# A change to a kernel

A Trainium2 kernel in Tile for eight cores. Each change is traced through the code before it is run; then its result is given, and at the end why.

## The inputs

From the reference program:

~~~python
kernel_name = 'mk_recurrent_d1_jaxref_r8_3e0b0f'
~~~

The reference program's inputs, by name, type and shape, before any split over the cores:

~~~text
L0_attn_x: bfloat16 [8, 512, 128]
L0_attn_Wq: bfloat16 [128, 128]
L0_attn_Wk: bfloat16 [128, 128]
L0_attn_Wv: bfloat16 [128, 128]
L0_attn_Wo: bfloat16 [128, 128]
L0_attn_compressibility: bfloat16 [16, 1, 1]
L0_attn_phase_threshold: bfloat16 [16, 1, 1]
L0_ffn_norm1_w: bfloat16 [128]
L0_ffn_norm2_w: bfloat16 [128]
L0_ffn_wq: bfloat16 [128, 128]
L0_ffn_wk: bfloat16 [128, 128]
L0_ffn_wv: bfloat16 [128, 128]
L0_ffn_wo: bfloat16 [128, 128]
L0_ffn_router_w: bfloat16 [128, 8]
L0_ffn_sh_gate: bfloat16 [128, 256]
L0_ffn_sh_up: bfloat16 [128, 256]
L0_ffn_sh_down: bfloat16 [256, 128]
L0_ffn_e_gate: bfloat16 [8, 128, 256]
L0_ffn_e_up: bfloat16 [8, 128, 256]
L0_ffn_e_down: bfloat16 [8, 256, 128]
~~~

## The kernel

This version passes the check below.

~~~python
import numpy as np
import ml_dtypes
import concourse.bass as bass
import concourse.tile as tile
from concourse import mybir
F32 = mybir.dt.float32
BF = mybir.dt.bfloat16
F16 = mybir.dt.float16
AF = mybir.ActivationFunctionType
OP = mybir.AluOpType
AX = mybir.AxisListType
RSQ8 = 8.0**-0.5
SHIFT = -141.0
LIM_MAX = 127000.0
LIM_MEAN = 1100.0
def input_shard_spec():
    return {"L0_attn_x": (("core_a", "core_b", "hbm"), None, None)}
def _consts():
    p = np.arange(128)
    ident = np.eye(128, dtype=np.float32)
    causal = np.where(p[:, None] <= p[None, :], 0.0, -1e30).astype(np.float32)
    oneB = np.stack([(p % 4 == 3) & (p % 32 < 8), SHIFT * (p % 32 == 3)], axis=1).astype(np.float32)
    maskA = (((p[:, None] % 32) // 16 == np.arange(2)[None, :]) & (p[:, None] % 16 < 8)).astype(np.float32)
    oneA = (((p[:, None] % 32) // 16 == np.arange(2)[None, :]) & (p[:, None] % 16 == 8)).astype(np.float32)
    iota = np.tile(np.arange(8, dtype=np.float32)[None, :], (128, 1))
    selA = np.zeros((16, 2, 128), np.float32)
    for g in range(2):
        for pp in range(128):
            selA[4 * (pp // 32) + 2 * g + (pp % 32) // 16, g, pp] = 1.0
    rowA = np.stack([p % 16 < 8, p % 16 == 8] * 2, axis=1)
    f32 = np.concatenate([oneB, maskA, oneA, iota, rowA, ident], axis=1).astype(np.float32)
    selE = np.zeros((128, 8, 128), np.float32)
    for e in range(8):
        selE[e, e, :] = 1.0
    hsel = (4 * (p // 32) + p % 4)[:, None] == np.arange(16)[None, :]
    bf = np.concatenate([ident, causal, causal, hsel], axis=1)
    b16 = ml_dtypes.bfloat16
    return f32, selA.reshape(16, 256), bf.astype(b16), selE.reshape(128, 1024).astype(b16)
def kernel(tc, ins, outs):
    nc = tc.nc
    out = outs[0]
    cf_np, sA_np, cb_np, sE_np = _consts()
    cf_d = nc.inline_tensor(cf_np, name="consts_f")
    sA_d = nc.inline_tensor(sA_np, name="consts_sa")
    cb_d = nc.inline_tensor(cb_np, name="consts_b")
    sE_d = nc.inline_tensor(sE_np, name="consts_se")
    I = {k[3:]: v[tuple(slice(None) for _ in v.shape)] for k, v in ins.items()}
    with (
        tc.sbuf_pool(name="cst", bufs=1) as cst,
        tc.sbuf_pool(name="wrk", bufs=2) as wrk,
        tc.psum_pool(name="pss", bufs=3) as pss,
        tc.psum_pool(name="psa", bufs=1) as psa,
    ):
        def sb(name, shape, dt=F32):
            return cst.tile(list(shape), dt, name=name)
        def ps2(dt=F32):
            return pss.tile([128, 2, 512 if dt == F32 else 1024], dt, tag="s", name="s")
        def bankof(tag, shape=(128, 512), dt=F32):
            return psa.tile(list(shape), dt, tag=tag, name=tag)
        x = sb("x", [128, 4, 128], BF)
        nc.sync.dma_start(out=x[:], in_=I["attn_x"][0].rearrange("(p t) d -> p t d", t=4))
        cb = sb("cb", cb_np.shape, BF)
        nc.scalar.dma_start(out=cb[:], in_=cb_d[:, :])
        wA = sb("wA", [128, 4, 128], BF)
        small = sb("small", [128, 4], BF)
        nc.scalar.dma_start(out=small[0:16, 2:3], in_=I["attn_compressibility"].rearrange("h a b -> h (a b)"))
        nc.sync.dma_start(out=wA[:, 0, :], in_=I["attn_Wq"][:, :])
        nc.scalar.dma_start(out=small[0:16, 3:4], in_=I["attn_phase_threshold"].rearrange("h a b -> h (a b)"))
        nc.sync.dma_start(out=wA[:, 1, :], in_=I["attn_Wk"][:, :])
        nc.scalar.preload_act_table_set("natural_log_exp_and_others")
        selA = sb("selA", [16, 256])
        nc.sync.dma_start(out=selA[:], in_=sA_d[:, :])
        cf = sb("cf", cf_np.shape)
        nc.sync.dma_start(out=cf[:], in_=cf_d[:, :])
        wB = sb("wB", [128, 4, 128], BF)
        nc.gpsimd.dma_start(out=wA[:, 2, :], in_=I["attn_Wv"][:, :])
        nc.gpsimd.dma_start(out=wB[:, 0, :], in_=I["ffn_wq"][:, :])
        nc.sync.dma_start(out=wB[:, 1, :], in_=I["ffn_wk"][:, :])
        nc.sync.dma_start(out=small[:, 0:1], in_=I["ffn_norm1_w"].unsqueeze(1))
        nc.sync.dma_start(out=wB[:, 2, :], in_=I["ffn_wv"][:, :])
        nc.sync.dma_start(out=wA[:, 3, :], in_=I["attn_Wo"][:, :])
        nc.sync.dma_start(out=wB[:, 3, :], in_=I["ffn_wo"][:, :])
        nc.sync.dma_start(out=small[:, 1:2], in_=I["ffn_norm2_w"].unsqueeze(1))
        rw = sb("rw", [128, 8], BF)
        nc.sync.dma_start(out=rw[:], in_=I["ffn_router_w"][:, :])
        selE = sb("selE", [128, 1024], BF)
        nc.sync.dma_start(out=selE[:], in_=sE_d[:, :])
        gw = sb("gw", [128, 9, 256], BF)
        uw = sb("uw", [128, 9, 256], BF)
        dw = sb("dw", [128, 9, 2, 128], BF)
        nc.sync.dma_start(out=gw[:, 8, :], in_=I["ffn_sh_gate"][:, :])
        nc.sync.dma_start(out=uw[:, 8, :], in_=I["ffn_sh_up"][:, :])
        nc.sync.dma_start(out=dw[:, 8], in_=I["ffn_sh_down"].rearrange("(f p) d -> p f d", p=128))
        oneB, qshift, maskA, oneA, iota = cf[:, 0:1], cf[:, 1:2], cf[:, 2:4], cf[:, 4:6], cf[:, 6:14]
        rowA, identf = cf[:, 14:18], cf[:, 18:146]
        identb, causal, hsel = cb[:, 0:128], cb[:, 128:384], cb[:, 384:400]
        zero = sb("zero", [128, 512], BF)
        nc.gpsimd.memset(zero[:].bitcast(F32), 0.0)
        cT = sb("cT", [128, 256], BF)
        nc.gpsimd.memset(cT[:].bitcast(F32), 0.0)
        mhalf = sb("mhalf", [128, 2])
        nc.gpsimd.memset(mhalf[:], -0.5)
        wqA = sb("wqA", [128, 2, 128], BF)
        wkA = sb("wkA", [128, 2, 128], BF)
        nc.gpsimd.memset(wqA[:].bitcast(F32), 0.0)
        nc.gpsimd.memset(wkA[:].bitcast(F32), 0.0)
        qkB = sb("qkB", [128, 2, 4, 512], BF)
        wqk = sb("wqk", [128, 2, 4, 8, 4], BF)
        vA = sb("vA", [128, 16, 2, 96], BF)
        vB = sb("vB", [128, 16, 2, 96], F16)
        for v in (vA, vB):
            nc.gpsimd.memset(v[:, :, :, 16:48].bitcast(F32), 0.0)
            for mh in range(2):
                nc.gpsimd.memset(v[:, :, mh, :].rearrange("p a (m c) -> p a m c", c=48)[:, :, :, 8:16], 1.0)
        prologue = tc.manual_schedule()
        prologue.__enter__()
        st = sb("st", [128, 4, 6])
        mv = sb("mv", [128, 4, 2])
        for t in range(4):
            nc.vector.bn_stats(st[:, t, :], x[:, t, :])
        for t in range(4):
            nc.vector.bn_aggr(mv[:, t, :], st[:, t, :])
        vv = sb("vv", [128, 2, 4])
        nc.vector.tensor_scalar(vv[:, 0, :], mv[:, :, 1], 1e-5, None, op0=OP.add)
        nc.vector.tensor_scalar(vv[:, 1, :], mv[:, :, 1], 1.0 + 1e-6, 1e-11, op0=OP.mult, op1=OP.add)
        lv, rr, sv = sb("lv", [128, 2, 4]), sb("rr", [128, 2, 4]), sb("sv", [16, 8])
        nc.scalar.activation(lv[:], vv[:], AF.Ln)
        nc.scalar.activation(sv[:, 0:1], small[0:16, 2:3], AF.Abs)
        nc.scalar.activation(rr[:], lv[:], AF.Exp, scale=-0.5)
        nc.scalar.activation(sv[:, 1:2], sv[:, 0:1], AF.Exp, scale=-1.0)
        nc.scalar.activation(sv[:, 2:3], sv[:, 1:2], AF.Ln, bias=1.0)
        rA, rB = rr[:, 0, :], rr[:, 1, :]
        xn = sb("xn", [128, 4, 128], BF)
        hn = sb("hn", [128, 4, 128])
        xn32 = sb("xn32", [128, 4, 128])
        def xn_op(t):
            nc.vector.tensor_scalar(xn[:, t, :], x[:, t, :], mv[:, t, 0:1], rA[:, t : t + 1], op0=OP.subtract, op1=OP.mult)
        xn_op(0)
        xn_op(1)
        nc.vector.tensor_scalar(sv[:, 3:4], small[0:16, 2:3], 0.0, 1e-6, op0=OP.max, op1=OP.add)
        nc.vector.tensor_tensor(sv[:, 4:5], sv[:, 2:3], sv[:, 3:4], op=OP.add)
        xn_op(2)
        nc.vector.reciprocal(sv[:, 5:6], sv[:, 4:5])
        xn_op(3)
        nc.vector.tensor_scalar(sv[:, 6:7], sv[:, 5:6], RSQ8, None, op0=OP.mult)
        nc.vector.scalar_tensor_tensor(sv[:, 7:8], small[0:16, 3:4], -1.0, sv[:, 5:6], op0=OP.mult, op1=OP.mult)
        for t in range(4):
            nc.vector.tensor_scalar(hn[:, t, :], x[:, t, :], mv[:, t, 0:1], rB[:, t : t + 1], op0=OP.subtract, op1=OP.mult)
        idle = bankof("accA")
        def warm(*cols, dst=idle):
            for n in cols:
                nc.tensor.matmul(dst[:, 0:n], lhsT=zero[:, 0:128], rhs=zero[:, 0:n], start=True, stop=True)
        warm(512, 512, 512)
        ptw = ps2(BF)
        for n in range(2):
            warm(*((), (512,))[n])
            nc.tensor.transpose(ptw[:, 0, 128 * n : 128 * n + 128], wA[:, n, :], identb)
        for n, dst in enumerate((wqA, wkA)):
            src = ptw[:, 0, 128 * n : 128 * n + 128].rearrange("p (i g c) -> p g i c", i=4, g=2)
            for g in range(2):
                d = dst[:, g, :].rearrange("p (c s) -> p c s", s=16)[:, :, 0:8]
                nc.scalar.activation(d, src[:, g].rearrange("p i (b d) -> p i b d", b=2), AF.Copy)
        pxt = ps2(BF)
        for t in range(4):
            warm(*((512, 512), (), (512,), (128,))[t])
            nc.tensor.transpose(pxt[:, 0, 128 * t : 128 * t + 128], xn[:, t, :], identb)
        xT = sb("xT", [128, 512], BF)
        nc.scalar.activation(xT[:].rearrange("c (p t) -> c t p", t=4), pxt[:, 0, 0:512].rearrange("c (t p) -> c t p", t=4), AF.Copy)
        psc = ps2()
        for g in range(2):
            nc.tensor.matmul(psc[:, 0, 2 * g : 2 * g + 2], lhsT=selA[:, 128 * g : 128 * g + 128], rhs=sv[:, 6:8], start=True, stop=True)
        warm(512, 384)
        sbA = sb("sbA", [128, 4])
        nc.vector.tensor_tensor(sbA[:], psc[:, 0, 0:4], rowA, op=OP.mult)
        nc.scalar.preload_act_table_set("sigmoid_and_others")
        nrm = sb("nrm", [128, 2])
        nc.gpsimd.tensor_copy(nrm[:, 0:1], small[:, 0:1])
        for n in range(2):
            nc.gpsimd.tensor_copy(wqk[:, n], wB[:, n, :].rearrange("p (i m d) -> p i d m", i=4, m=4))
        nc.gpsimd.tensor_copy(qkB[:, 0].rearrange("p m q -> p (m q)"), qshift.broadcast_to([128, 2048]))
        nc.gpsimd.tensor_copy(qkB[:, 1].rearrange("p m q -> p (m q)"), oneB.broadcast_to([128, 2048]))
        prologue.__exit__(None, None, None)
        qA = sb("qA", [128, 2, 512], BF)
        kA = sb("kA", [128, 4, 512], BF)
        def projA_q(g):
            pq = bankof("accB")[:]
            nc.tensor.matmul(pq, lhsT=wqA[:, g, :], rhs=xT[:], start=True, stop=True)
            nc.vector.tensor_scalar(qA[:, g, :], pq, sbA[:, 2 * g : 2 * g + 1], sbA[:, 2 * g + 1 : 2 * g + 2], op0=OP.mult, op1=OP.add)
        def projA_k(g):
            pk = ps2()[:, 0, :] if g == 0 else bankof("accA")[:]
            nc.tensor.matmul(pk, lhsT=wkA[:, g, :], rhs=xT[:], start=True, stop=True)
            for b in range(2):
                if g == 0:
                    nc.scalar.activation(kA[:, b, :], pk, AF.Identity, bias=oneA[:, b : b + 1], scale=maskA[:, b : b + 1])
                else:
                    nc.vector.tensor_scalar(kA[:, 2 + b, :], pk, maskA[:, b : b + 1], oneA[:, b : b + 1], op0=OP.mult, op1=OP.add)
        wvo = sb("wvo", [128, 2, 128], BF)
        hT = sb("hT", [128, 512], BF)
        hL = sb("hL", [128, 512], BF)
        qk2 = sb("qk2", [128, 2, 2, 512], BF)
        def wv_prep(tag):
            ptv = bankof(tag, (128, 1024), BF)
            for n in range(2):
                nc.tensor.transpose(ptv[:, 128 * n : 128 * n + 128], wA[:, 2 + n, :], identb)
            nc.vector.tensor_copy(wvo[:].rearrange("p n c -> p (n c)"), ptv[:, 0:256])
        def h_prep(tag):
            pht = bankof(tag)
            for t in range(4):
                nc.tensor.transpose(pht[:, 128 * t : 128 * t + 128], hn[:, t, :], identf)
            nc.vector.tensor_scalar(hT[:], pht[:], nrm[:, 0:1], None, op0=OP.mult)
            nc.vector.scalar_tensor_tensor(hL[:], pht[:], nrm[:, 0:1], hT[:], op0=OP.mult, op1=OP.subtract)
        def vproj(dst, parts, w, tag):
            pv = bankof(tag)
            for t in range(4):
                for n, lhs in enumerate(parts):
                    nc.tensor.matmul(pv[:, 128 * t : 128 * t + 128], lhsT=lhs[:, 128 * t : 128 * t + 128], rhs=w, start=n == 0, stop=n == len(parts) - 1)
            src = pv[:].rearrange("p (a h m c) -> p a h m c", a=16, h=2, m=2)
            for mh in range(2):
                d = dst[:, :, mh, :].rearrange("p a (m c) -> p a m c", c=48)[:, :, :, 0:8]
                nc.vector.tensor_copy(d, src[:, :, mh])
        def projB(n, tag):
            pq = bankof(tag)
            w = wqk[:, n].rearrange("p i d m -> p (i d m)")
            nc.tensor.matmul(pq[:], lhsT=w, rhs=hT[:], start=True, stop=False)
            nc.tensor.matmul(pq[:], lhsT=w, rhs=hL[:], start=False, stop=True)
            if n == 0:
                nc.vector.tensor_copy(qk2[:, n, 0, :], pq[:])
            else:
                nc.vector.tensor_scalar(qk2[:, n, 0, :], pq[:], 1.0, 0.0, op0=OP.mult, op1=OP.add, accum_out=gd[:, 0:1])
            nc.gpsimd.tensor_tensor(sq[:, n, :], qk2[:, n, 0, :], qk2[:, n, 0, :], op=OP.mult)
            nc.vector.tensor_tensor(qk2[:, n, 1, :], pq[:], qk2[:, n, 0, :], op=OP.subtract)
            scr = tc.dram_tile([2, 128, 512], BF, name=f"scr{n}")
            nc.sync.dma_start(out=scr.rearrange("a p q -> p a q"), in_=qk2[:, n])
            scrs[n] = scr
        scrs = {}
        def spread():
            for n in range(2):
                for r, part in enumerate(((0, 0, 1), (0, 1, 0))[n]):
                    dst = qkB[:].rearrange("(j r) n m q -> j r n (m q)", r=4)[:, r, n]
                    nc.sync.dma_start(out=dst, in_=scrs[n][part].rearrange("(j m) q -> j (m q)", m=4))
        def expert_loads():
            for h in range(2):
                es = slice(4 * h, 4 * h + 4)
                nc.sync.dma_start(out=gw[:, es, :], in_=I["ffn_e_gate"][es].rearrange("e d f -> d e f"))
                nc.sync.dma_start(out=uw[:, es, :], in_=I["ffn_e_up"][es].rearrange("e d f -> d e f"))
                nc.sync.dma_start(
                    out=dw[:, es].rearrange("p e f d -> p (e f) d"),
                    in_=I["ffn_e_down"][es].rearrange("e (f p) d -> p (e f) d", p=128),
                )
        sq = sb("sq", [128, 2, 512], BF)
        gd = sb("gd", [128, 1])
        km = sb("km", [128, 1], BF)
        gh = sb("gh", [16, 8])
        flag = sb("flag", [1, 1], mybir.dt.int32)
        def guard_norms(n):
            if n == 0:
                nc.vector.scalar_tensor_tensor(km[:], gd[:], 512.0**-2, gd[:], op0=OP.mult, op1=OP.mult)
            pn = bankof(("accB", "accA")[n])
            nc.tensor.matmul(pn[0:16, :], lhsT=hsel, rhs=sq[:, n, :], start=True, stop=True)
            nc.vector.reduce_max(gh[:, n : n + 1], pn[0:16], axis=AX.X)
        def guard_sums():
            pm = bankof("accB")
            nc.tensor.matmul(pm[0:16, 0:1], lhsT=hsel, rhs=km[:], start=True, stop=True)
            nc.vector.scalar_tensor_tensor(gh[:, 2:3], pm[0:16, 0:1], LIM_MAX / LIM_MEAN, gh[:, 1:2], op0=OP.mult, op1=OP.max)
            nc.vector.tensor_tensor(gh[:, 3:4], gh[:, 2:3], gh[:, 0:1], op=OP.mult)
            nc.vector.tensor_scalar(gh[:, 4:5], gh[:, 3:4], LIM_MAX, None, op0=OP.is_gt)
        def guard_flag():
            pf = bankof("accB")
            nc.tensor.matmul(pf[0:1, 0:1], lhsT=gh[:, 4:5], rhs=gh[:, 4:5], start=True, stop=True)
            nc.vector.tensor_copy(flag[:], pf[0:1, 0:1])
        def guard():
            eng = (mybir.EngineType.PE, mybir.EngineType.DVE, mybir.EngineType.SP)
            bad = nc.values_load(flag[0:1, 0:1], engines=eng, min_val=0, max_val=16)
            with tc.If(bad > 0):
                Mx = sb("Mx", [128, 4, 4, 4])
                for m in range(4):
                    for qt in range(4):
                        for p in range(2):
                            ps = ps2()
                            for j in range(2):
                                r = slice(32 * (2 * p + j), 32 * (2 * p + j) + 32)
                                nc.tensor.matmul(ps[:, j, :], lhsT=qkB[r, 0, m, 128 * qt : 128 * qt + 128], rhs=qkB[r, 1, m, :], start=True, stop=True)
                            nc.vector.reduce_max(Mx[:, qt, m, 2 * p : 2 * p + 2], ps[:], axis=AX.X)
                Mb = sb("Mb", [128, 2, 4, 16], BF)
                mv_ = Mx[:].rearrange("p t m i -> p t (m i)")
                nc.vector.tensor_scalar(mv_, mv_, -1.0, SHIFT, op0=OP.mult, op1=OP.add)
                nc.vector.tensor_copy(Mb[:, 0], mv_)
                nc.vector.tensor_tensor(Mb[:, 1], mv_, Mb[:, 0], op=OP.subtract)
                Mt = sb("Mt", [16, 2, 512], BF)
                for n in range(2):
                    pt = ps2(BF)
                    for qt in range(4):
                        nc.tensor.transpose(pt[0:16, 0, 128 * qt : 128 * qt + 128], Mb[:, n, qt, :], identb)
                    nc.vector.tensor_copy(Mt[:, n, :], pt[0:16, 0, 0:512])
                for n in range(2):
                    for m in range(4):
                        nc.sync.dma_start(out=qkB[:].rearrange("(i s) n m q -> i s n m q", s=32)[:, 3 + 4 * n, 0, m, :], in_=Mt[4 * m : 4 * m + 4, n, :])
        acc = {}
        def bank(key, tag):
            if key not in acc:
                acc[key] = bankof(tag)
            return acc[key]
        def vsl(v, kt, i, m):
            return v[:, kt * 4 + i, m // 2, 32 * (m % 2) : 32 * (m % 2) + 32]
        def s_B(hf, m, kp, p):
            ps = ps2()
            for k in range(2):
                kt = 2 * kp + k
                for j in range(2):
                    i = 2 * p + j
                    r = slice(32 * i, 32 * i + 32)
                    nc.tensor.matmul(ps[:, j, 256 * k : 256 * k + 256], lhsT=qkB[r, 1, m, 128 * kt : 128 * kt + 128], rhs=qkB[r, 0, m, 256 * hf : 256 * hf + 256], start=True, stop=True)
            return ps
        def act_B(hf, m, kp, p, ps):
            P = wrk.tile([128, 2, 2, 256], BF, tag="PB", name="PB", bufs=5)
            nc.scalar.activation(P[:].rearrange("p a b c -> p (a b c)"), ps[:].rearrange("p a b -> p (a b)"), AF.Exp, scale=RSQ8)
            return P
        def av_B(hf, m, kp, Ps):
            X = bank(("B", hf), "accB")
            for k in range(2):
                kt = 2 * kp + k
                first, last = (m % 2 == 0 and kt == 0), (m % 2 == 1 and kt == 3)
                for i in range(4):
                    nc.tensor.matmul(X[32 * i : 32 * i + 32, 256 * (m // 2) : 256 * (m // 2) + 256], lhsT=vsl(vB, kt, i, m), rhs=Ps[i // 2][:, i % 2, k, :], start=first, stop=last, skip_group_check=True)
        A_N = (512, 512, 256)
        A_D = (128, 256, 128)
        A_P = (((0, 0, 0, 512),), ((3, 0, 384, 128), (1, 128, 128, 384)), ((2, 0, 256, 256),))
        def s_A(m, p, kind):
            ps = ps2()
            for kt, c, q0, nq in A_P[kind]:
                for j in range(2):
                    i = 2 * p + j
                    r = slice(32 * i, 32 * i + 32)
                    nc.tensor.matmul(ps[:, j, c : c + nq], lhsT=kA[r, m, 128 * kt : 128 * kt + 128], rhs=qA[r, m // 2, q0 : q0 + nq], start=c == 0, stop=False, skip_group_check=True)
            nd = A_D[kind]
            for j in range(2):
                nc.tensor.matmul(ps[:, j, 0:nd], lhsT=identb, rhs=causal[:, 0:nd], start=False, stop=True, skip_group_check=True)
            return ps
        def act_A(m, p, kind, ps):
            n = A_N[kind]
            T = wrk.tile([128, 2, 256 if n == 256 else 512], F32, tag=f"T{n}", name="T", bufs=4 if n == 256 else 11)
            nc.scalar.activation(T[:, :, 0:n], ps[:, :, 0:n], AF.Sigmoid, scale=2.0)
            return T
        pool_n = (4, 5, 10, 11, 16, 17, 22, 23)
        def dve_A(m, p, kind, T, pool):
            n = A_N[kind]
            P = wrk.tile([128, 2, 512], BF, tag="PA", name="PA", bufs=11)
            if pool:
                U = wrk.tile([128, 2, 256], F32, tag="U", name="U", bufs=1)
                nc.gpsimd.tensor_tensor(U[:], T[:], T[:], op=OP.mult)
                nc.gpsimd.tensor_tensor(P[:, :, 0:n], U[:], T[:], op=OP.subtract)
            else:
                nc.vector.scalar_tensor_tensor(P[:, :, 0:n], T[:, :, 0:n], -1.0, T[:, :, 0:n], op0=OP.add, op1=OP.mult)
            return P
        def av_A(m, p, kind, P):
            X = bank(("A", m // 2), "accA")
            for kt, c, q0, nq in A_P[kind]:
                first = m % 2 == 0 and kt == 0
                last = m % 2 == 1 and kt == 2
                for j in range(2):
                    i = 2 * p + j
                    nc.tensor.matmul(X[32 * i : 32 * i + 32, q0 : q0 + nq], lhsT=vsl(vA, kt, i, m), rhs=P[:, j, c : c + nq], start=first, stop=last, skip_group_check=True)
        ZA = sb("ZA", [128, 16, 32], F16)
        sA = sb("sA", [128, 512])
        def finish_A(mh):
            X = bank(("A", mh), "accA")
            TX = wrk.tile([128, 16, 2, 16], F32, tag="TX", name="TX", bufs=2)
            nc.vector.transpose(TX[:].rearrange("p a b c -> p (a b c)"), X[:])
            rd = wrk.tile([128, 16, 2], F32, tag="rd", name="rd", bufs=2)
            nc.vector.tensor_scalar(rd[:], TX[:, :, :, 8], -2.5e-7, None, op0=OP.add)
            nc.vector.reciprocal(rd[:], rd[:])
            zz = ZA[:].rearrange("p a (h m d) -> p a h m d", h=2, m=2)[:, :, mh]
            nc.vector.tensor_tensor(zz, TX[:, :, :, 0:8], rd[:].unsqueeze(3).broadcast_to([128, 16, 2, 8]), op=OP.mult)
        ctxA = sb("ctxA", [128, 512], F16)
        def ctx_A():
            nc.vector.transpose(ctxA[:], ZA[:].rearrange("p a b -> p (a b)"))
        def post_A():
            cv = ctxA[:].rearrange("c (p t) -> c t p", t=4)
            pa = bankof("accA")
            for t in range(4):
                nc.tensor.matmul(pa[:, 128 * t : 128 * t + 128], lhsT=cv[:, t, :], rhs=wvo[:, 1, :], start=True, stop=True)
            nc.vector.tensor_copy(sA[:], pa[:])
        X2 = sb("X2", [128, 512])
        h2b = sb("h2b", [128, 512], BF)
        xe = sb("xe", [128, 8, 256], BF)
        cw = sb("cw", [128, 2, 8])
        def chain(hf):
            def pb(dt=F32):
                return bankof(("accA", "accB")[hf], (128, 512) if dt == F32 else (128, 1024), dt)[:]
            def w(name, shape, dt=F32):
                return wrk.tile(list(shape), dt, tag=name, name=name, bufs=2)
            hs = slice(256 * hf, 256 * hf + 256)
            cs = [slice(256 * hf + 128 * t, 256 * hf + 128 * t + 128) for t in range(2)]
            ctx, X = w("ctxB", [128, 256], F16), bank(("B", hf), "accB")
            TX = w("TXB", [128, 2, 8, 2, 16])
            nc.vector.transpose(TX[:].rearrange("p h a b c -> p (h a b c)"), X[:])
            rd = w("rdB", [128, 2, 8, 2])
            nc.vector.reciprocal(rd[:], TX[:, :, :, :, 8])
            Z = w("ZB", [128, 8, 32], F16)
            for mh in range(2):
                zz = Z[:].rearrange("p a (h m d) -> p a h m d", h=2, m=2)[:, :, mh]
                nc.vector.tensor_tensor(zz, TX[:, mh, :, :, 0:8], rd[:, mh].unsqueeze(3).broadcast_to([128, 8, 2, 8]), op=OP.mult)
            nc.vector.transpose(ctx[:], Z[:].rearrange("p a b -> p (a b)"))
            yield
            px = pb()
            for t in range(2):
                nc.tensor.matmul(px[:, 128 * t : 128 * t + 128], lhsT=ctx[:, 128 * t : 128 * t + 128], rhs=wB[:, 3, :], start=True, stop=True)
            nc.vector.tensor_tensor(X2[:, hs], px[:, 0:256], xn32[:].rearrange("p t d -> p (t d)")[:, hs], op=OP.add)
            ms, junk, r2 = w("ms", [128, 2]), w("junk", [128, 256]), w("r2", [128, 2])
            for t in range(2):
                jt = junk[:, 128 * t : 128 * t + 128]
                if hf == 0:
                    nc.vector.scalar_tensor_tensor(jt, X2[:, cs[t]], 1.0 / 128, X2[:, cs[t]], op0=OP.mult, op1=OP.mult, accum_out=ms[:, t : t + 1])
                else:
                    nc.scalar.activation(jt, X2[:, cs[t]], AF.Square, scale=128.0**-0.5, accum_out=ms[:, t : t + 1])
            if hf == 1:
                yield
            nc.vector.tensor_scalar(ms[:], ms[:], 1e-6, None, op0=OP.add)
            nc.gpsimd.tensor_tensor(r2[:], ms[:], mhalf[:], op=OP.pow)
            yield
            h2 = w("h2", [128, 256])
            for t in range(2):
                c = slice(128 * t, 128 * t + 128)
                nc.vector.tensor_scalar(h2[:, c], X2[:, cs[t]], r2[:, t : t + 1], None, op0=OP.mult)
            yield
            ph2 = pb()
            for t in range(2):
                c = slice(128 * t, 128 * t + 128)
                nc.tensor.transpose(ph2[:, c], h2[:, c], identf)
            h2l = w("h2l", [128, 256], BF)
            nc.vector.tensor_scalar(h2b[:, hs], ph2[:, 0:256], nrm[:, 1:2], None, op0=OP.mult)
            nc.vector.scalar_tensor_tensor(h2l[:], ph2[:, 0:256], nrm[:, 1:2], h2b[:, hs], op0=OP.mult, op1=OP.subtract)
            yield
            pl = pb()[:, 0:16].rearrange("p (t e) -> p t e", t=2)
            for t in range(2):
                nc.tensor.matmul(pl[:, t, :], lhsT=h2b[:, cs[t]], rhs=rw[:], start=True, stop=False)
                nc.tensor.matmul(pl[:, t, :], lhsT=h2l[:, 128 * t : 128 * t + 128], rhs=rw[:], start=False, stop=True)
            lg, mx, ix = w("lg", [128, 2, 8]), w("mx", [128, 2, 8]), w("ix", [128, 2, 8], mybir.dt.uint32)
            nc.vector.tensor_copy(lg[:], pl)
            for t in range(2):
                nc.vector.max(mx[:, t, :], lg[:, t, :])
            ee, th = w("ee", [128, 2, 8]), w("th", [128, 2, 8])
            nc.vector.tensor_tensor(ee[:], mx[:], mx[:, :, 0:1].broadcast_to([128, 2, 8]), op=OP.subtract)
            yield
            nc.scalar.activation(th[:], ee[:], AF.Tanh, scale=0.5)
            for t in range(2):
                nc.vector.max_index(ix[:, t, :], mx[:, t, :], lg[:, t, :])
            ixf = w("ixf", [128, 2, 2])
            nc.vector.tensor_copy(ixf[:], ix[:, :, 0:2])
            oh = w("oh", [128, 2, 2, 8])
            io = iota.unsqueeze(1).broadcast_to([128, 2, 8])
            for k in range(2):
                nc.vector.tensor_tensor(oh[:, k], io, ixf[:, :, k : k + 1].broadcast_to([128, 2, 8]), op=OP.is_equal)
            yield
            om, sm, dd, u = w("om", [128, 2, 8]), w("sm", [128, 2]), w("dd", [128, 2]), w("u", [128, 2])
            nc.vector.tensor_scalar(om[:], th[:], -1.0, 1.0, op0=OP.mult, op1=OP.add)
            nc.vector.reciprocal(om[:], om[:])
            if hf == 1:
                yield
            nc.vector.scalar_tensor_tensor(om[:], th[:], 1.0, om[:], op0=OP.add, op1=OP.mult)
            nc.vector.reduce_sum(sm[:], om[:], axis=AX.X)
            if hf == 1:
                yield
            nc.vector.reciprocal(sm[:], sm[:])
            nc.vector.scalar_tensor_tensor(dd[:], om[:, :, 1], -1.0, sm[:], op0=OP.add, op1=OP.mult)
            yield
            nc.scalar.activation(u[:], dd[:], AF.Tanh, scale=-0.5)
            yield
            w12 = w("w12", [128, 2, 2])
            nc.vector.tensor_scalar(w12[:, :, 0], u[:], 0.5, 0.5, op0=OP.mult, op1=OP.add)
            nc.vector.tensor_scalar(w12[:, :, 1], u[:], -0.5, 0.5, op0=OP.mult, op1=OP.add)
            for k in range(2):
                nc.vector.tensor_tensor(oh[:, k], oh[:, k], w12[:, :, k : k + 1].broadcast_to([128, 2, 8]), op=OP.mult)
            if hf == 1:
                yield
                nc.vector.tensor_tensor(cw[:], oh[:, 0], oh[:, 1], op=OP.add)
                return
            cmb = w("cmb", [128, 2, 8], BF)
            nc.vector.tensor_tensor(cmb[:], oh[:, 0], oh[:, 1], op=OP.add)
            yield
            pct = pb(BF)
            for t in range(2):
                nc.tensor.transpose(pct[0:8, 128 * t : 128 * t + 128], cmb[:, t, :], identb)
            nc.vector.tensor_copy(cT[0:8, :], pct[0:8, 0:256])
            for g in range(4):
                yield
                pc = pb()
                for k in range(2):
                    e = 2 * g + k
                    nc.tensor.matmul(pc[:, 256 * k : 256 * k + 256], lhsT=selE[:, 128 * e : 128 * e + 128], rhs=cT[:], start=True, stop=True)
                pcv = pc.rearrange("p (b n) -> p b n", b=2)
                nc.vector.tensor_tensor(xe[:, 2 * g : 2 * g + 2, :], pcv, h2b[:, hs].unsqueeze(1).broadcast_to([128, 2, 256]), op=OP.mult)
        every = [sb(f"every{h}", [128, 8, 256], BF) for h in range(2)]
        mine = [sb(f"mine{h}", [128, 256], BF) for h in range(2)]
        eorder = [8] + list(range(8)) + list(range(9))
        xf = x[:].rearrange("p t d -> p (t d)")
        ov = out.rearrange("r (p t) d -> p r t d", t=4)
        units = []
        units += [("A", m, p, kind) for m in range(4) for kind in range(3) for p in range(2)]
        for g in range(2):
            units += [("B", g, m, kp, p) for m in range(4) for kp in range(2) for p in range(2)]
        with tc.manual_schedule():
            projA_q(0)
            projA_k(0)
            warm(512, 512)
            h_prep("accA")
            todo = {}
            def at(step, f, *a):
                todo.setdefault(step, []).append((f, a))
            def pool_misc():
                nc.gpsimd.tensor_copy(nrm[:, 1:2], small[:, 1:2])
                for t in range(4):
                    nc.gpsimd.tensor_scalar(xn32[:, t, :], x[:, t, :], mv[:, t, 0:1], rA[:, t : t + 1], op0=OP.subtract, op1=OP.mult)
            ch = [chain(0), chain(1)]
            def step_chain(hf):
                next(ch[hf], None)
            def stt(n):
                state["P", n] = dve_A(*units[n][1:], state.pop(("T", n)), n in pool_n)
            def flush_A(n0):
                for n in (n0, n0 + 1):
                    av_A(*units[n][1:], state.pop(("P", n)))
            at(30, pool_misc)
            at(-1, lambda: s_of(2))
            at(-1, projB, 0, "accB")
            at(1, projB, 1, "accA")
            at(1, spread)
            at(3, projA_q, 1)
            at(5, projA_k, 1)
            at(7, vproj, vB, (hT, hL), wB[:, 2, :], "accB")
            at(8, wv_prep, "accA")
            at(9, guard_norms, 0)
            at(10, guard_norms, 1)
            at(11, guard_sums)
            at(12, vproj, vA, (xT,), wvo[:, 0, :], "accA")
            at(13, guard_flag)
            dve_n = [n for n in range(24) if n not in pool_n]
            for n, stp in zip(dve_n, (13, 14, 15, 16, 18, 19, 20, 22, 23, 24, 25, 26, 28, 29, 31, 32)):
                at(stp, stt, n)
            for n in pool_n:
                at(n + 1, stt, n)
            at(14, guard)
            at(14, expert_loads)
            for k, stp in enumerate((17, 19, 19, 22, 25, 25, 28, 31, 31, 34, 37, 37)):
                at(stp, flush_A, 2 * k)
            for n in range(13, 17):
                at(n, lambda: warm(512, dst=bank("idle", "accB")))
            at(26, finish_A, 0)
            at(38, finish_A, 1)
            at(50, lambda: warm(512, 512, dst=bankof("accA")))
            at(54, lambda: warm(480, dst=ps2()[:, 0, :]))
            for stp in (41, 43, 45, 46, 47, 49, 49, 51, 51, 52, 53, 54):
                at(stp, step_chain, 0)
            at(39, ctx_A)
            at(44, post_A)
            state = {}
            def s_of(n):
                if n < len(units) and n not in state:
                    u = units[n]
                    state[n] = (s_A if u[0] == "A" else s_B)(*u[1:])
            s_of(0)
            s_of(1)
            for f, a in todo.pop(-1):
                f(*a)
            for n in range(len(units)):
                s_of(n + 2)
                u = units[n]
                if u[0] == "A":
                    state["T", n] = act_A(*u[1:], state.pop(n))
                else:
                    state["P", n] = act_B(*u[1:], state.pop(n))
                    if u[4]:
                        at(n + 1, av_B, *u[1:4], (state.pop(("P", n - 1)), state.pop(("P", n))))
                for f, a in sorted(todo.pop(n, []), key=lambda z: z[0] is not av_B):
                    f(*a)
            with tc.collective(replica_groups=[list(range(8))], shared_outs=[every[0][:], every[1][:]], sems=2) as cc:
                def down(hf, py, hh, e, first, last):
                    for f in range(2):
                        for tt in range(2):
                            nc.tensor.matmul(py[:, 128 * tt : 128 * tt + 128], lhsT=hh[:, 256 * f + 128 * tt : 256 * f + 128 * tt + 128], rhs=dw[:, e, f, :], start=first and f == 0 and tt == 0, stop=last and f == 1, skip_group_check=True)
                def final(hf, fin):
                    hs = slice(256 * hf, 256 * hf + 256)
                    gg = wrk.tile([128, 256], F32, tag="gg", name="gg")
                    parts = (slice(0, 256),) if hf == 0 else (slice(0, 128), slice(128, 256))
                    eng = (nc.gpsimd, nc.vector)[hf]
                    for c in parts:
                        nc.scalar.activation(gg[:, c], fin[:, c], AF.Silu)
                    for c in parts:
                        eng.tensor_tensor(gg[:, c], gg[:, c], sA[:, hs][:, c], op=OP.mult)
                    for c in parts:
                        eng.tensor_tensor(mine[hf][:, c], gg[:, c], xf[:, hs][:, c], op=OP.add)
                    cc.remote_dma_broadcast_einops(every[hf][:], mine[hf][:], remote_sem=cc.sems[hf], repeat="R p f -> S p R f")
                def half_row():
                    return wrk.tile([128, 2, 2, 256], BF, tag="PB", name="yb", bufs=5)[:, 0, 0, :]
                fin1, fin1b = (wrk.tile([128, 2, 512], F32, tag="T512", name=f"fin1{c}", bufs=11)[:, 0, 0:256] for c in "ab")
                fin1c = half_row()
                def gu(k):
                    hf, n, e = k // 9, k % 9, eorder[k]
                    hs = slice(256 * hf, 256 * hf + 256)
                    pr = ps2()
                    pg, pu = pr[:, 0, :], pr[:, 1, :]
                    src = xe[:, e, :] if e < 8 and hf == 0 else h2b[:, hs]
                    for f in range(2):
                        nc.tensor.matmul(pg[:, 256 * f : 256 * f + 256], lhsT=gw[:, e, 128 * f : 128 * f + 128], rhs=h2b[:, hs], start=True, stop=True)
                    for f in range(2):
                        nc.tensor.matmul(pu[:, 256 * f : 256 * f + 256], lhsT=uw[:, e, 128 * f : 128 * f + 128], rhs=src, start=True, stop=True)
                    sg = wrk.tile([128, 512], BF, tag="sg", name="sg", bufs=4)
                    nc.scalar.activation(sg[:], pg, AF.Silu)
                    return pu, sg
                def mul(k, pu, sg):
                    hh = wrk.tile([128, 512], BF, tag="hh", name="hh", bufs=5)
                    if k in (0, 1, 4, 7, 10):
                        ub = wrk.tile([128, 2, 256], F32, tag="T256", name="ub", bufs=4)[:].rearrange("p a b -> p (a b)")
                        nc.scalar.activation(ub, pu, AF.Copy)
                        nc.gpsimd.tensor_tensor(hh[:], ub, sg[:], op=OP.mult)
                        return hh
                    nc.vector.tensor_tensor(hh[:], pu, sg[:], op=OP.mult)
                    return hh
                py0 = bankof("accA")
                def dn(k, hh):
                    hf, n, e = k // 9, k % 9, eorder[k]
                    if hf == 0:
                        if n == 8:
                            nc.tensor.matmul(py0[:, 0:256], lhsT=identf, rhs=X2[:, 0:256], start=False, stop=False, skip_group_check=True)
                        down(0, py0, hh, e, n == 0, n == 8)
                        if n == 8:
                            final(0, py0)
                        return
                    if n == 8:
                        down(1, y1(), hh, e, False, False)
                        gather(ysl[6])
                        gather(ysl[7], True)
                        final(1, y1())
                        return
                    py = ps2()[:, 0, :] if n == 7 else bankof("accB" if n % 2 == 0 else "accA")
                    down(1, py, hh, e, True, True)
                    if n in (0, 3):
                        prev = X2[:, 256:512] if n == 0 else fin1[:]
                        for t in range(2):
                            c = slice(128 * t, 128 * t + 128)
                            nc.vector.scalar_tensor_tensor(fin1[:, c], py[:, c], cw[:, t, e : e + 1], prev[:, c], op0=OP.mult, op1=OP.add)
                    else:
                        ys = half_row() if n > 4 else wrk.tile([128, 256], F32, tag="ys", name="ys", bufs=3)
                        ysl[n] = ys
                        if n == 6:
                            t2 = [a.rearrange("p (t d) -> p t d", t=2) for a in (ys, py[:, 0:256])]
                            nc.vector.tensor_tensor(t2[0], t2[1], cw[:, :, e : e + 1].broadcast_to([128, 2, 128]), op=OP.mult)
                        else:
                            for t in range(2):
                                c = slice(128 * t, 128 * t + 128)
                                nc.scalar.activation(ys[:, c], py[:, c], AF.Copy, scale=cw[:, t, e : e + 1])
                        if n == 2:
                            nc.gpsimd.tensor_tensor(fin1b[:], ysl[1][:], ys[:], op=OP.add)
                        elif n == 4:
                            nc.gpsimd.tensor_tensor(fin1c[:], fin1b[:], ys[:], op=OP.add)
                    if n == 5:
                        gather(fin1, lhs=identf)
                    elif n == 7:
                        gather(ysl[5])
                        gather(fin1c)
                ysl = {}
                def y1():
                    if "y1" not in acc:
                        acc["y1"] = ps2()[:, 0, :]
                    return acc["y1"]
                def gather(src, last=False, lhs=identb):
                    first = "y1" not in acc
                    nc.tensor.matmul(y1()[:, 0:256], lhsT=lhs, rhs=src[:], start=first, stop=last, skip_group_check=True)
                for k in sorted(todo):
                    for f, a in todo[k]:
                        f(*a)
                live, hhs = {0: gu(0)}, {}
                step_chain(1)
                chain_at = {2: 1, 3: 1, 4: 1, 7: 1, 8: 1}
                for k in range(18 + 3):
                    for n in (k, k + 1) if k in (2, 3) else (k,):
                        if n < 18 and n not in live and n not in hhs:
                            live[n] = gu(n)
                    if k == 11:
                        step_chain(1)
                    if 0 <= k - 3 < 18:
                        dn(k - 3, hhs.pop(k - 3))
                    for _ in range(chain_at.get(k, 0)):
                        step_chain(1)
                    if k in (0, 2):
                        step_chain(0)
                    if k < 18:
                        hhs[k] = mul(k, *live.pop(k))
                    for _ in range({5: 1, 8: 1, 9: 2, 11: 2}.get(k, 0)):
                        step_chain(1)
                for hf in range(2):
                    cc.wait_inc(cc.sems[hf], 16, acquire=[every[hf][:]])
                    for q in range(2):
                        (nc.sync, nc.scalar)[q].dma_start(out=ov[:, 4 * q : 4 * q + 4, 2 * hf : 2 * hf + 2, :], in_=every[hf][:, 4 * q : 4 * q + 4, :].rearrange("p r (t d) -> p r t d", t=2))
~~~

## The check

Each version is built for the chip and then run in the instruction-level simulator with its race detector on. The run must end, and the outputs must be finite and agree with the reference within bounds. A version can fail by a data race, a semaphore race, a deadlock, NaN or inf, wrong values, a read of memory that it has not written, or a refusal by the build. The simulator fills memory that was never written with NaN and refuses most reads of bytes that still belong to an earlier tile. Tile gives a tile its slot at its first write; tiles of one tag take their slots in the order in which the code first writes them, while other ready work may be reordered; a deadlock over slots is found when the kernel is built.

## Change 1, to the kernel above

~~~diff
--- before.py
+++ after.py
@@ -273,14 +273,13 @@
             bad = nc.values_load(flag[0:1, 0:1], engines=eng, min_val=0, max_val=16)
             with tc.If(bad > 0):
                 Mx = sb("Mx", [128, 4, 4, 4])
+                ps = bankof("accB")
                 for m in range(4):
                     for qt in range(4):
-                        for p in range(2):
-                            ps = ps2()
-                            for j in range(2):
-                                r = slice(32 * (2 * p + j), 32 * (2 * p + j) + 32)
-                                nc.tensor.matmul(ps[:, j, :], lhsT=qkB[r, 0, m, 128 * qt : 128 * qt + 128], rhs=qkB[r, 1, m, :], start=True, stop=True)
-                            nc.vector.reduce_max(Mx[:, qt, m, 2 * p : 2 * p + 2], ps[:], axis=AX.X)
+                        for i in range(4):
+                            r = slice(32 * i, 32 * i + 32)
+                            nc.tensor.matmul(ps[:], lhsT=qkB[r, 0, m, 128 * qt : 128 * qt + 128], rhs=qkB[r, 1, m, :], start=True, stop=True)
+                            nc.vector.reduce_max(Mx[:, qt, m, i : i + 1], ps[:], axis=AX.X)
                 Mb = sb("Mb", [128, 2, 4, 16], BF)
                 mv_ = Mx[:].rearrange("p t m i -> p t (m i)")
                 nc.vector.tensor_scalar(mv_, mv_, -1.0, SHIFT, op0=OP.mult, op1=OP.add)
@@ -288,10 +287,10 @@
                 nc.vector.tensor_tensor(Mb[:, 1], mv_, Mb[:, 0], op=OP.subtract)
                 Mt = sb("Mt", [16, 2, 512], BF)
                 for n in range(2):
-                    pt = ps2(BF)
+                    pt = bankof("accB", (128, 1024), BF)
                     for qt in range(4):
-                        nc.tensor.transpose(pt[0:16, 0, 128 * qt : 128 * qt + 128], Mb[:, n, qt, :], identb)
-                    nc.vector.tensor_copy(Mt[:, n, :], pt[0:16, 0, 0:512])
+                        nc.tensor.transpose(pt[0:16, 128 * qt : 128 * qt + 128], Mb[:, n, qt, :], identb)
+                    nc.vector.tensor_copy(Mt[:, n, :], pt[0:16, 0:512])
                 for n in range(2):
                     for m in range(4):
                         nc.sync.dma_start(out=qkB[:].rearrange("(i s) n m q -> i s n m q", s=32)[:, 3 + 4 * n, 0, m, :], in_=Mt[4 * m : 4 * m + 4, n, :])
@@ -533,13 +532,13 @@
             at(11, guard_sums)
             at(12, vproj, vA, (xT,), wvo[:, 0, :], "accA")
             at(13, guard_flag)
+            at(13, guard)
+            at(13, expert_loads)
             dve_n = [n for n in range(24) if n not in pool_n]
             for n, stp in zip(dve_n, (13, 14, 15, 16, 18, 19, 20, 22, 23, 24, 25, 26, 28, 29, 31, 32)):
                 at(stp, stt, n)
             for n in pool_n:
                 at(n + 1, stt, n)
-            at(14, guard)
-            at(14, expert_loads)
             for k, stp in enumerate((17, 19, 19, 22, 25, 25, 28, 31, 31, 34, 37, 37)):
                 at(stp, flush_A, 2 * k)
             for n in range(13, 17):
~~~

### Trace

1. The diff by hunk.
 - Hunk 1, inside `tc.If(bad > 0)`: the per-`p` tiles `ps2()` (tag "s", two banks, three slots) become one `ps = bankof("accB")` (pool psa, one bank, one slot). It is rewritten for each `m`, `qt`, `i`, and `Mx[:, qt, m, i : i + 1]` receives each result.
 - Hunk 2: `pt` moves from tag "s" to `bankof("accB", (128, 1024), BF)`, and its indices lose the middle 0.
 - Hunk 3: `guard` and `expert_loads` move from step 14 to step 13, queued right after `guard_flag` and before the `stt` loops.

2. Hunk 1, shapes and values. `bankof` defaults to [128, 512] float32, which is 2048 B, exactly one bank.
 - First trip, m=0, qt=0, i=0: r = 0:32, lhsT is `qkB[0:32, 0, 0, 0:128]`, rhs is `qkB[0:32, 1, 0, :]`. The output is [128, 512], 512 fp32 columns, so one legal matmul. `reduce_max` along X gives [128, 1] into `Mx[:, 0, 0, 0:1]`.
 - Middle trip, m=2, qt=1, i=2: r = 64:96, into `Mx[:, 1, 2, 2:3]`.
 - Last trip, m=3, qt=3, i=3: r = 96:128, into `Mx[:, 3, 3, 3:4]`.
 The old index was 2p+j with r starting at 32(2p+j). With i = 2p+j, the same row group lands in the same column. All 4·4·4 = 64 elements per partition of `Mx` are written before `mv_` reads them. The loop variable `p` is gone, and no later line of the branch uses it.

3. Hunk 1, row tiles. i = 0..3 put the operands at partitions 0, 32, 64 and 96, which are four different row tiles of the array, and all four now write one bank. The Trainium skill's PSUM page warns that two TensorE writes from different row tiles into one bank and quadrant collide, and that queue order alone does not separate them. Can the matmul of i=1 start while that of i=0 is still writing?
 - Between them stands `nc.vector.reduce_max(Mx[:, qt, m, i : i + 1], ps[:], axis=AX.X)`, which reads the whole tile.
 - The reduction needs matmul i complete (read after write, PE to DVE).
 - Matmul i+1 overwrites the bytes that the reduction reads (write after read, DVE to PE), so PE waits for DVE.
 Each pair of matmuls is thus separated by a full cross-engine chain, at every i and also across the wrap from i=3 to the next `qt`. The suspected collision closes on that `reduce_max` line. The price is time: 64 serial round trips in the taken branch.

4. Matmul flags. Every matmul has `start=True, stop=True`, so each overwrites all 512 columns and nothing accumulates from the previous i. The preceding occupant's has_written bits do not matter.

5. Hunk 2, the transposes. [128, 1024] in BF is 2048 B, one bank. For n=0, qt=0 the output is `pt[0:16, 0:128]`, from `Mb[:, 0, 0, :]` of [128, 16]. For qt=3 it is `pt[0:16, 384:512]`. Output dtype equals input dtype, runs are of even length, and starts are at 256-byte multiples. The copy reads `pt[0:16, 0:512]`: exactly the four written stretches, so no unwritten byte is read. Transposes overwrite rather than accumulate, so clearing bits within the bank is harmless.

6. Slot order of "accB". There is one slot, so each tile's first write needs every access of the previous tile to be behind it.
 - The users in order are `pq` of `projB(0)` at −1, `projA_q(1)` at 3, `vproj` for vB at 7, `pn` at 9, `pm` at 11, `pf` at 13.
 - Then come `ps`, `pt` (n=0), `pt` (n=1).
 - Then comes the "idle" tile of `warm(512, dst=bank("idle", "accB"))` at steps 13 to 16, and later ("B", 0).
 The dangerous one is "idle": `acc` keeps that tile, and it is written again at 14, 15 and 16. If `ps` were first written between two of those writes, `ps` would wait for "idle" to end while PE's own queue held the later idle writes behind `ps`.

7. Does the new order avoid that? The step-13 list is filled in the order of the `at` calls: `guard_flag`, `guard`, `expert_loads`, then `stt` for n=0, then the warm from `for n in range(13, 17)`. The `pool_n` calls go to 5, 6, 11, 12, 17, 18, 23, 24, none at 13. `sorted(..., key=lambda z: z[0] is not av_B)` is stable, and no `av_B` is present at step 13. So `guard` comes before the first idle write. `bankof` for "idle" is also called only when the lambda runs: the call to `bank` is inside the lambda body. No `ps` or `pt` falls within idle's life, and the cycle does not form. Hunk 3 is what closes it; with `guard` still at 14 it would have been open.

8. Inside the branch: `pf` is last read by `nc.vector.tensor_copy(flag[:], pf[0:1, 0:1])`, before the If. `ps` is last read by the reduction of (3, 3, 3). Its next tile `pt` n=0 is written only after `Mb`, which depends on all of `Mx`. `pt` n=1 waits for the copy into `Mt[:, 0, :]`, a DVE instruction earlier than anything that needs `pt` n=1. The idle warm waits for the copy of `Mt[:, 1, :]`. All waits point backwards in each engine's order. When the branch is not taken, a later tile must still obtain a slot last named inside the If; the printed code hands tag "s" over in just that form, and Tile generates these waits.

9. The step earlier: `flag` is written on DVE and then loaded by PE, DVE and SP, a dependency that Tile tracks. `qkB` was filled by `spread` at step 1 and by the prologue's Pool copies, and its first reader outside the guard is `s_B` of unit 24, issued at step 22. The branch's DMAs into `qkB` still precede that. The engines used in the branch are PE, DVE and SP, which match `eng`.

10. Neighbours of the moved block. On DVE, `stt` for n=0 now follows the guard instead of preceding it. T512 has 11 slots; units 0..13 of the long kinds fill ten, unit 14 the eleventh, and unit 15 needs the slot freed by `stt` 0 at step 13. ACT's wait there depends on DVE only, and the guard's DVE work needs PE and nothing from ACT beyond past steps: `s_of(15)` was already issued ahead of it on PE, and its slot needs `act_A(12)`, already issued. No cycle appears. `expert_loads` writes gw, uw and dw for experts 0..7, first read in the final phase.

11. Weighing. No fault was found. The riskiest new access is the reuse of one accB bank by four row tiles, closed by the `reduce_max` between successive matmuls; next is the slot order against "idle", closed by `at(13, guard)` standing before the warm loop. The arithmetic of the guard is unchanged. The forecast is a pass, with a small remainder for slot handling around the If.

Verdict before the run: it passes the check (chance of passing: 91 in 100).

### Result

The version passed the check.

## Why change 1 passed

A near version deadlocked:

~~~text
concourse.bass_interp.DeadlockException: Deadlock detected!
Tile T_673 (needed by I-674, InstActivation from kernel.py::342) is waiting for a slot of tag 'T512' of pool 'wrk' (bufs=11); all of that tag's slots are held by T_304, T_313, T_334, T_341, T_375, T_388, T_406, T_417, T_456, T_476, T_663.
Tile s_495 (needed by I-493, BassTileConditionalBlock from kernel.py::274) is waiting for a slot of tag 's' (without tag= or offset=, a tile's tag is its name) of pool 'pss' (bufs=3); only 1 of that tag's slots is held (by s_469), but this control-flow block can't start until as many are free as its body uses.
[cut]
~~~

From that version to this one:

~~~diff
--- before.py
+++ after.py
@@ -274,12 +274,11 @@
             with tc.If(bad > 0):
                 Mx = sb("Mx", [128, 4, 4, 4])
+                ps = bankof("accB")
                 for m in range(4):
                     for qt in range(4):
-                        for p in range(2):
-                            ps = ps2()
-                            for j in range(2):
-                                r = slice(32 * (2 * p + j), 32 * (2 * p + j) + 32)
-                                nc.tensor.matmul(ps[:, j, :], lhsT=qkB[r, 0, m, 128 * qt : 128 * qt + 128], rhs=qkB[r, 1, m, :], start=True, stop=True)
-                            nc.vector.reduce_max(Mx[:, qt, m, 2 * p : 2 * p + 2], ps[:], axis=AX.X)
+                        for i in range(4):
+                            r = slice(32 * i, 32 * i + 32)
+                            nc.tensor.matmul(ps[:], lhsT=qkB[r, 0, m, 128 * qt : 128 * qt + 128], rhs=qkB[r, 1, m, :], start=True, stop=True)
+                            nc.vector.reduce_max(Mx[:, qt, m, i : i + 1], ps[:], axis=AX.X)
                 Mb = sb("Mb", [128, 2, 4, 16], BF)
                 mv_ = Mx[:].rearrange("p t m i -> p t (m i)")
@@ -289,8 +288,8 @@
                 Mt = sb("Mt", [16, 2, 512], BF)
                 for n in range(2):
-                    pt = ps2(BF)
+                    pt = bankof("accB", (128, 1024), BF)
                     for qt in range(4):
-                        nc.tensor.transpose(pt[0:16, 0, 128 * qt : 128 * qt + 128], Mb[:, n, qt, :], identb)
-                    nc.vector.tensor_copy(Mt[:, n, :], pt[0:16, 0, 0:512])
+                        nc.tensor.transpose(pt[0:16, 128 * qt : 128 * qt + 128], Mb[:, n, qt, :], identb)
+                    nc.vector.tensor_copy(Mt[:, n, :], pt[0:16, 0:512])
                 for n in range(2):
                     for m in range(4):
~~~

The fragile place is the start of `tc.If(bad > 0)`, because `at(13, guard)` now stands before the `stt` of unit 0.

By step 13 `s_of(15)` has been issued. Long units 0–3, 6–9 and 12–14 take all 11 T512 slots, so `act_A` of unit 15 waits for the slot that `stt` 0 frees. That `stt` follows the guard on the Vector queue.

The near version's message supplies the deciding rule: a control-flow block cannot start until as many slots of a tag are free as its body uses. Its body took tag "s" through `ps2()` in both loops. The message shows `s_469` holding one of three "s" slots, and `T_673` waiting with all 11 T512 slots held.

No T512 slot is freed before `stt` 0, so `T_673`, the twelfth tile of its tag, is unit 15's. `T_663` of unit 14 already holds its slot, so the one "s" tile still held before the block, `s_469`, is unit 15's too. The block waits for `s_469`, its activation waits for T512, and the release waits behind the block.

Here `ps = bankof("accB")` and `pt = bankof("accB", (128, 1024), BF)` take no "s" slot, so the block no longer depends on `act_A` of unit 15. The accB slot is free after `nc.vector.tensor_copy(flag[:], pf[0:1, 0:1])`, and the first "idle" write comes after the guard.

In the passing kernel, `at(14, guard)` came after `stt` 0 at step 13.

The trace in hindsight. Step 10 came nearest: it counted T512 correctly and noted that the guard needs nothing from pending ACT work. It did not say that the removed `ps2()` tiles would have made the block wait for exactly that work. Step 11 instead ranks the row tiles and "idle" as the risks.

Step 6 is false in one place: "The users in order are `pq` of `projB(0)` at −1". `projA_q(0)` takes accB earlier. The slot argument is unaffected.

The build accepting the program settles the remainder that step 11 left for slot handling around the If in this version. Step 7's deadlock with `guard` at 14 is not run. The simulator pass leaves the row-tile question on the chip to step 3's dependency argument.

To carry over. When a conditional block is moved earlier in a schedule, count for each tag its body uses the slots held at that point, and check that none that the block needs free is released only by work that waits behind the block.
